# A change to a kernel

A Trainium2 kernel in raw Bass. Each change is traced through the code before it is run; then its result is given, and at the end why.

## The inputs

From the reference program:

~~~python
kernel_name = 'mk_lm_tower_d2_tok_ids256_r4_230e69'
~~~

The reference program's inputs, by name, type and shape:

~~~text
x: int32 [2, 1024]
L0_tok_W: float32 [50257, 64]
L0_attn_Wq: float32 [64, 64]
L0_attn_Wkv: float32 [128, 64]
L0_attn_Wproj: float32 [64, 64]
L0_attn_bproj: float32 [64]
L0_ffn_ln1_w: float32 [64]
L0_ffn_ln2_w: float32 [64]
L0_ffn_wq: float32 [64, 64]
L0_ffn_wk: float32 [32, 64]
L0_ffn_wv: float32 [32, 64]
L0_ffn_wo: float32 [64, 64]
L0_ffn_router_w: float32 [8, 64]
L0_ffn_w1: float32 [8, 170, 64]
L0_ffn_w2: float32 [8, 64, 170]
L0_ffn_w3: float32 [8, 170, 64]
L1_attn_u_w: float32 [192, 64]
L1_attn_u_b: float32 [192]
L1_attn_v_w: float32 [192, 64]
L1_attn_v_b: float32 [192]
L1_attn_o_w: float32 [64, 192]
L1_attn_o_b: float32 [64]
L1_attn_t_w: float32 [64, 64]
L1_attn_t_b: float32 [64]
L1_attn_pos_w: float32 [8, 1]
L1_attn_pos_b: float32 [8]
L1_attn_rpe_lw: float32 [3, 8, 8]
L1_attn_rpe_lb: float32 [3, 8]
L1_attn_out_w: float32 [192, 8]
L1_attn_out_b: float32 [192]
L1_ffn_weight: float32 [64, 64]
L1_ffn_bias: float32 [64]
~~~

## The kernel

This version passes the check below. Parts that the changes do not touch are left out, as marked.

~~~python
from contextlib import ExitStack
import numpy as np
import concourse.bass as bass
from concourse import mybir
F32 = mybir.dt.float32
F32R = mybir.dt.float32r
BF16 = mybir.dt.bfloat16
I32 = mybir.dt.int32
ALU = mybir.AluOpType
ACT = mybir.ActivationFunctionType
AXX = mybir.AxisListType.X
P = 128
B, N, C = 2, 1024, 64
NT = N // P
H1 = 8
NH, NKV, HD = 4, 2, 16
NE, HID = 8, 170
# ... lines 18 to 22 left out
L = N // 2
NB = N // L
NW = 3
WINDOW = {(0, 0): 0, (0, 1): 1, (1, 0): 2, (1, 1): 0}
NU = L // 2 // P
NM = L // P
NK = L // P
CONSTANTS = {n: i + 1 for i, n in enumerate(("geo_zero", "geo_ones", "va1_ones", "va2_zero", "va2_ones", "wst_zero",
# ... lines 31 to 36 left out
TERMS_Q = [0, 0, 0, 1, 1, 2]
TERMS_K = [0, 1, 2, 0, 1, 0]
MROW = 16 * len(TERMS_Q)
KROWS = MROW + 3
TOPK_OFF = float(NE)
LAG = 4
GSLOTS = LAG + 1
ALL_PAIRS = 4 * NPAIR
DOWNS = {(n, n3): [] for n in range(ALL_PAIRS) for n3 in range(3)}
for _n in range(LAG, ALL_PAIRS):
    if _n < 2 * LAG:
        DOWNS[_n, 1] += [m for m in (2 * (_n - LAG) - 1,) if m >= 0]
        DOWNS[_n, 2] += [2 * (_n - LAG)]
# ... lines 50 to 67 stand in the diff
               ("wo2", P), ("v3", 2 * D1), ("u3", 2 * D1), ("o3", 3 * P), ("t3", P), ("w4", P),
               ("bproj", P), ("ub", 2 * D1), ("vb", 2 * D1), ("ob", P), ("tb", P), ("b4", P), ("ln2", P),
               ("ln1", 1), ("mask_c", P), ("mask_k", 16), ("eidx", P), ("enum", P)):
    WCOLS[_n] = (_at, _at + _w)
    _at += _w
WTOT = _at
RCOLS = {}
_at = 0
for _n, _w in (("lag", 2 * P), ("ones", P), ("l0", P), ("l1", P), ("l2", P), ("pw", 1), ("pb", 1), ("b0", 1), ("b1", 1),
               ("b2", 1), ("outw", NW * D1), ("alt", NM * 2)):
# ... lines 78 to 87 left out
def spread(v, dim, n):
    v = v.unsqueeze(dim)
    shape = list(v.shape)
    shape[dim] = n
    return v.broadcast_to(shape)
def build(nc, idx, emb, pe, wpack, rpack, epack, ident, bfc, rope, tm, tu, tk, scr_q, scr_k, out):
    with ExitStack() as ctx:
        def sb(name, shape, dt=F32):
            return ctx.enter_context(nc.sbuf_tensor(name, shape, dt))
        def sem(name):
            return ctx.enter_context(nc.semaphore(name))
        ps = ctx.enter_context(nc.psum_tensor("ps", [P, 8, 512], F32))
        idx_s = sb("idx_s", [P, NT * B], I32)
        w = sb("w", [P, WTOT])
        rp = sb("rp", [P, RTOT])
        ew = sb("ew", [P, ETOT - NSPLIT])
        idt = sb("idt", [P, P])
        bfc_s = sb("bfc_s", [P, 3 * P + B * NPAIR * P], BF16)
        arena = sb("arena", [P, 2 * NT * N])
        tu_s = sb("tu_s", [P, 2, NU, L])
        tk_s = sb("tk_s", [P, 2, NK, L // 2])
        h = sb("h", [P, NT, B, C])
        xc = sb("xc", [P, NT, B, C])
        sq = sb("sq", [P, NT, B, C])
        x1 = sb("x1", [P, NT, B, C])
        xT = sb("xT", [P, N])
        st = sb("st", [P, 12, NT * B])
        rw = sb("rw", [P, 8, NT * B * NE])
        def W(name, lo=0, hi=None):
            a, b = WCOLS[name]
            return w[:, a + lo:(b if hi is None else a + hi)]
# ... lines 119 to 121 left out
        def E(name, lo=0, hi=None):
            a, b = ECOLS[name]
            return ew[:, a - NSPLIT + lo:(b if hi is None else a + hi) - NSPLIT]
        def EP(piece, name, lo, hi):
            a = ECOLS[name][0]
            return piece[:, a + lo:a + hi]
        mask_ts, mask_st, ident_b = bfc_s[:, 0:P], bfc_s[:, P:2 * P], bfc_s[:, 2 * P:3 * P]
# ... lines 129 to 131 left out
        def plan(region, *parts):
            at, views = 0, []
            for shape, dt in parts:
                cols = int(np.prod(shape)) // (2 if dt == BF16 else 1)
                v = region[:, at:at + cols]
                at += cols
                v = v if dt == F32 else v.bitcast(dt)
                names = ["a", "b", "c", "d"][:len(shape)]
                if len(shape) > 1:
                    v = v.rearrange("p (%s) -> p %s" % (" ".join(names), " ".join(names)),
                                    **dict(zip(names[1:], shape[1:])))
# ... lines 143 to 152 stand in the diff
        zacc = (xc[:].rearrange("p j b c -> p (j b c)"), sq[:].rearrange("p j b c -> p (j b c)"))
        us, vs, osp, prd = plan(arena, ([NT, 384], F32), ([NT, 384], F32), ([NB * NK, 2, 384], F32), ([4, 2, 384], F32))
        _, yT3 = plan(arena, ([NT, 384], F32), ([NT, 3, P], F32))
        gt2 = sb("gt2", [P, P])
        af = sb("af", [P, NK, 2, NW, D1])
        afx = sb("afx", [P, 2, NW, D1])
# ... lines 159 to 166 stand in the diff
        with ExitStack() as experts:
            e_hi, e_lo, xs = (experts.enter_context(nc.sbuf_tensor(n, sh, F32R)) for n, sh in (
                ("e_hi", [P, NSPLIT]), ("e_lo", [P, NSPLIT]), ("xs", [P, B, N])))
        share = sb("share", [P, 2 * NSPLIT + B * N])
        pe_s, va1, kf1, qf1, qr, kr_, gt, rh, geo = plan(
            share, ([NT, C], F32), ([NT, 132], F32), ([NT, B, C], F32), ([N], F32), ([N], F32), ([N], F32),
            ([2, L], F32), ([4, 2 * P], F32), ([2, NM, 32], F32))
        kr = kr_[0:64]
        veo, y3, ssum = plan(share, ([2, NB, NU, 384], F32), ([2, 384], F32), ([2 * NB, 2, 384], F32))
# ... lines 176 to 180 left out
        def S(name):
            if name not in names:
                names[name] = sem(name)
            return names[name]
        def mm(o, l, r, start=True, stop=True, **kw):
            return nc.tensor.matmul(o, l, r, start=start, stop=stop, **kw)
        block = ctx.enter_context(nc.Block())
        @block.sync
        def _(sp):
            sp.dma_start(idx_s[:], idx).then_inc(ld_idx, 16)
            sp.dma_start(rp[:], rpack).then_inc(ld_rp, 16)
            sp.dma_start(idt[:], ident).then_inc(ld_id, 16)
            sp.dma_start(pe_s[:], pe).then_inc(ld_pe, 16)
            sp.dma_start(w[:], wpack).then_inc(ld_w, 16)
            sp.dma_start(rope_s[:], rope).then_inc(ld_rope, 16)
            sp.dma_start(bfc_s[:], bfc).then_inc(ld_bf, 16)
            sp.wait_ge(gathered[0], 8 * NT * B)
            sp.wait_ge(gathered[1], 8 * NT * B)
            for s in range(2):
                sp.dma_start(tm_s[:, s], tm[s]).then_inc(ld_m, 16)
            sp.dma_start(ew[:], epack[:, NSPLIT:ETOT]).then_inc(ld_e, 16)
# ... lines 202 to 228 stand in the diff
                             sq[:, 4 * a:4 * a + 4].rearrange("p j b c -> p (j b c)")).then_inc(S("stored"), 16)
            sp.wait_ge(S("stored"), 32)
        @block.gpsimd
        def _(pool):
            def step(ins):
                chain[0] += 1
                ins.then_inc(pool_chain, 1)
                pool.wait_ge(pool_chain, chain[0])
# ... lines 237 to 248 left out
            nc.gpsimd.memset(va2[:], 0.0).then_inc(S("constants"), 1)
            pool.wait_ge(S("constants"), CONSTANTS["va2_zero"])
            nc.gpsimd.memset(va2[:, :, :, :, HD:HD + 1], 1.0).then_inc(S("constants"), 1)
# ... lines 252 to 255 left out
            nc.gpsimd.memset(kst[MROW:KROWS], 1.0).then_inc(S("constants"), 1)
# ... lines 257 to 268 left out
            nc.gpsimd.tensor_tensor(veo[:, 1, 1], vs[:, 4:6], vs[:, 6:8], ALU.subtract).then_inc(S("odd"), 1)
            for n in range(NB * NK):
                kt, i = n // NB, n % NB
                for o in range(NB):
                    q = NB * n + o
                    pool.wait_ge(S("prd"), q + 1)
                    if i == 0:
                        dst = osp[:, o * NK + kt]
                    else:
                        dst = ssum[:, (kt % 2) * NB + o]
# ... lines 279 to 281 left out
                    nc.gpsimd.tensor_tensor(dst[:, 0], p1[:, 0], p1[:, 1], ALU.subtract).then_inc(S("part"), 1)
                    nc.gpsimd.tensor_tensor(dst[:, 1], p2[:, 0], p2[:, 1], ALU.add).then_inc(S("part"), 1)
        @block.tensor
        def _(pe):
            def transposes(src, banks, ready, done, values=(1, 2)):
                for j in range(NT):
                    if j % 4 == 0:
                        pe.wait_ge(ready, values[j // 4])
                    ins = nc.tensor.transpose(ps[:, banks + j // 4, (j % 4) * P:(j % 4 + 1) * P],
                                              src[:, j].rearrange("p b c -> p (b c)"), idt[:])
                    if j % 4 == 3:
                        ins.then_inc(done, 1)
# ... lines 294 to 305 left out
            for i in range(LAYERS + 1):
                pe.wait_ge(S("r_sq"), i + 1)
                mm(ps[:, 0, 0:2 * P], RP("ones"), rh[:, 1]).then_inc(S("r_ss"), 1)
                if i < LAYERS:
                    pe.wait_ge(S("r_act"), i + 1)
                    mm(ps[:, 1, 0:2 * P], RP("l%d" % i), rh[:, 3]).then_inc(S("r_lin"), 1)
# ... lines 312 to 316 left out
            for c in range(2):
                pe.wait_ge(S(("xT1_lo", "xT1_hi")[c]), 1)
                mm(ps[:, 4 + c], W("q1"), xT[:, c * 512:(c + 1) * 512]).then_inc(S("q1"), 1)
            pe.wait_ge(S("r_act"), LAYERS + 1)
            nc.tensor.transpose(ps[:, 7, 0:P], rh[:, 3, 0:P], idt[:])
            nc.tensor.transpose(ps[:, 7, P:2 * P], rh[:, 3, P:2 * P], idt[:]).then_inc(S("r_T"), 1)
            KVB = (0, 1, 2, 3)
            for j in range(NT):
                mm(ps[:, KVB[j // 2], (j % 2) * 256:(j % 2 + 1) * 256], xT[:, j * P:(j + 1) * P], W("kv1")).then_inc(S("kv1"), 1)
            keep_warm(6, 6)
            pe.wait_ge(S("constants"), CONSTANTS["va1_ones"])
            for j in range(NT):
# ... lines 329 to 331 left out
                ins = mm(ps[:, 6, 0:P + 1], kf1[:, j].rearrange("p b c -> p (b c)"), va1[:, j, 0:P + 1],
# ... lines 333 to 336 left out
            for j in range(NT):
                ins = mm(ps[:, j // 2, (j % 2) * 256:(j % 2) * 256 + 144], qf1[:, j * P:(j + 1) * P], cbd[:])
# ... lines 339 to 341 left out
            transposes(sq, 4, S("attn1"), S("T1b"))
# ... lines 343 to 345 left out
            for s in range(2):
                for q in range(NM):
                    ins = mm(ps[32 * q:32 * q + 32, 4 + s], geo[:, s, q, :], tm_s[:, s, q, :], tile_position=(0, 32 * q))
                ins.then_inc(S("gf"), 1)
            for q in range(NM):
                a = RCOLS["alt"][0] + 2 * q
                ins = mm(ps[32 * q:32 * q + 32, 6, 0:2], geo[:, 0, q, :], rp[:, a:a + 2], tile_position=(0, 32 * q))
            ins.then_inc(S("gf"), 1)
            pe.wait_ge(S("gt_done"), 4)
            def transfer(n, bank):
                lhs = gt2[:] if n == 2 * NK else gt[:, 1 - n % 2, n // 2 * P:(n // 2 + 1) * P]
                for x in range(2):
                    ins = mm(ps[:, bank + x, 0:288], lhs, RP("outw")[:, x * 288:(x + 1) * 288])
# ... lines 359 to 364 left out
            transposes(sq, 2, S("n2"), S("T2"))
            for name, bank, rows in (("q2", 4, P), ("q2r", 6, P), ("k2", 0, 64), ("k2r", 2, 64)):
                for c in range(2):
                    if name == "q2":
                        pe.wait_ge(S(("xT2_lo", "xT2_hi")[c]), 1)
                    ins = mm(ps[0:rows, bank + c], W(name), xT[:, c * 512:(c + 1) * 512])
                ins.then_inc(S("qk2"), 1)
            pe.wait_ge(S("qrot"), 1)
            for j in range(NT):
                ins = mm(ps[:, 4, j * 64:(j + 1) * 64], xT[:, j * P:(j + 1) * P], W("v2"))
            ins.then_inc(S("v2"), 1)
            pe.wait_ge(S("krot"), 1)
            for n in range(EARLY_AF, 2 * NK + 1):
                transfer(n, 2 * (n - EARLY_AF))
            pe.wait_ge(S("stacks0"), 12 * 16)
# ... lines 380 to 469 stand in the diff
                pe.wait_ge(S("fhl"), 2 * half + 2)
                for b in range(B):
                    bank = (0, 4)[b] + half
                    for j in range(4 * half, 4 * half + 4):
                        ins = nc.tensor.transpose(ps[:, bank, (j % 4) * P:(j % 4 + 1) * P],
                                                  fhl[:, j, b].rearrange("p q c -> p (q c)"), idt[:])
                    ins.then_inc(S("Te"), 1)
            pe.wait_ge(S("e_split"), 2)
            pe.wait_ge(S("xs_lo"), B)
            for b in range(B):
                pe.wait_ge(S("xs_hi"), b + 1)
                for j in range(NT):
                    o = ps[:, 6, (j * B + b) * 8:(j * B + b + 1) * 8]
                    mm(o, xs[:, b, j * P:(j + 1) * P], EP(e_hi, "rt", 0, 8), start=True, stop=False)
                    ins = mm(o, xs[:, b, j * P:(j + 1) * P], EP(e_lo, "rt", 0, 8), start=False, stop=True)
# ... lines 485 to 487 left out
            def up(t, pr, n3):
# ... lines 489 to 495 left out
                for m, name in enumerate(("w1", "w3")):
                    o = ps[:, 2 * (n % 3) + m]
                    mm(o, EP(e_hi, name, tile * P, (tile + 1) * P), rhs, start=True, stop=False)
                    ins = mm(o, EP(e_lo, name, tile * P, (tile + 1) * P), rhs, start=False, stop=True)
                ins.then_inc(S("up"), 1)
            def down(t, pr):
# ... lines 502 to 507 left out
                mm(ps[:, 7], selw(b, pr), wst[:, hf * 512:(hf + 1) * 512]).then_inc(S("wbp"), 1)
                pe.wait_ge(S("gated"), 3 * (n + 1))
                o = ps[:, 6]
                for k in range(2):
                    e = 2 * pr + k
                    mm(o[64 * k:64 * k + 64], E("w2m", e * 64, (e + 1) * 64), gh[:, n % GSLOTS, k, :], start=True, stop=False,
                       tile_position=(0, 64 * k), skip_group_check=True)
                mm(o, E("w2r", pr * P, (pr + 1) * P), gh[:, n % GSLOTS, 2, :], start=False, stop=True,
                   skip_group_check=True).then_inc(S("down"), 1)
            def experts_out(t):
# ... lines 518 to 521 left out
                for j in range(4 * hf, 4 * hf + 4):
                    ins = mm(ps[:, hf, (j % 4) * P + b * 64:(j % 4) * P + b * 64 + 64], zacc[b][:, j * P:(j + 1) * P], E("ii"))
# ... lines 524 to 542 left out
            def uv(n):
                tile = n % NT
                at = (tile // 4) * L + (1 - tile // 2 % 2) * (L // 2) + tile % 2 * P
                bank = 4 + n % 4 if n < NT else tile
                mm(ps[:, bank, 0:384], xT[:, at:at + P], W(("v3", "u3")[n // NT])).then_inc(S("uv"), 1)
# ... lines 548 to 617 left out
        def _(act):
            chain = [0]
            def step(ins):
                chain[0] += 1
                ins.then_inc(act_chain, 1)
                act.wait_ge(act_chain, chain[0])
            def evac(bank, done_wait, value, out_sem, scale=None):
                act.wait_ge(done_wait, value)
                if scale is None:
                    nc.scalar.copy(xT[:, 0:512], ps[:, bank]).then_inc(out_sem, 1)
                else:
                    nc.scalar.activation(xT[:, 0:512], ps[:, bank], ACT.Copy, scale=scale).then_inc(out_sem, 1)
            def squares(i, src):
                for a in range(2):
                    act.wait_ge(S("centred"), 2 * i + a + 1)
                    nc.scalar.activation(sq[:, 4 * a:4 * a + 4], src[:, 4 * a:4 * a + 4], ACT.Square).then_inc(S("squared"), 1)
# ... lines 634 to 640 left out
            nc.scalar.activation(rh[:, 0], RP("lag"), ACT.Identity, scale=RP("pw"), bias=RP("pb")).then_inc(S("r_h"), 1)
            for i in range(LAYERS):
# ... lines 643 to 645 left out
                nc.scalar.activation(rh[:, 2], ps[:, 0, 0:2 * P], ACT.Sqrt, scale=1.0 / R).then_inc(S("r_rms"), 1)
# ... lines 647 to 652 left out
            nc.scalar.activation(rh[:, 2], ps[:, 0, 0:2 * P], ACT.Sqrt, scale=1.0 / R).then_inc(S("r_rms"), 1)
            evac(2, S("T1"), 1, S("xT1_lo"))
            next_function(ACT.Exp)
            act.wait_ge(S("qmin"), 1)
            nc.scalar.activation(qf1[:], tmp[:], ACT.Exp).then_inc(S("qexp"), 1)
            for a in range(2):
                act.wait_ge(S("kmin"), a + 1)
                nc.scalar.activation(kf1[:, 4 * a:4 * a + 4], kf1[:, 4 * a:4 * a + 4], ACT.Exp).then_inc(S("kexp"), 1)
            for a in range(2):
                act.wait_ge(S("kf1"), a + 1)
                nc.scalar.copy(va1[:, 4 * a:4 * a + 4, 0:P].rearrange("p j (b c) -> p j b c", b=B),
# ... lines 664 to 666 left out
            for s in range(2):
                act.wait_ge(S("gf"), s + 1)
                nc.scalar.copy(gt[:, s], ps[:, 4 + s]).then_inc(S("gt_done"), 1)
            nc.scalar.copy(gt2[:, 1:P], ps[:, 4, 1:P]).then_inc(S("gt_done"), 1)
            act.wait_ge(S("gf"), 3)
            nc.scalar.copy(gt2[:, 0:1], ps[:, 6, 0:1]).then_inc(S("gt_done"), 1)
            def af_copy(n, bank):
                act.wait_ge(S("afp"), n + 1)
                dst = afx[:, 1] if n == 2 * NK else af[:, n // 2, n % 2]
                nc.scalar.copy(dst.rearrange("p d c -> p (d c)").rearrange("p (x c) -> p x c", x=2),
                               ps[:, bank:bank + 2, 0:288]).then_inc(S("af_done"), 1)
# ... lines 678 to 686 left out
            next_function(ACT.Exp)
            evac(2, S("T2"), 1, S("xT2_lo"), scale=W("ln1"))
            act.wait_ge(S("gf"), 3)
            act.wait_ge(S("qrot"), 2)
            nc.scalar.copy(pieces_q[:, 0], qr[:]).then_inc(S("rounded"), 1)
            act.wait_ge(S("qrot"), 3)
            nc.scalar.copy(pieces_k[0:64, 0], kr[:]).then_inc(S("rounded"), 1)
            act.wait_ge(S("rest"), 1)
            nc.scalar.copy(pieces_q[:, 1], tmp[:]).then_inc(S("rounded"), 1)
            act.wait_ge(S("rest"), 2)
            nc.scalar.copy(pieces_k[0:64, 1], qf1[0:64]).then_inc(S("rounded"), 1)
            act.wait_ge(S("v2"), 1)
            act.wait_ge(S("constants"), CONSTANTS["va2_ones"])
            nc.scalar.copy(va2[:, :, :, :, 0:HD],
                           ps[:, 4].rearrange("p (j b k d) -> p j b k d", j=NT, b=B, k=NKV)).then_inc(S("va2"), 1)
            for n in range(EARLY_AF, 2 * NK + 1):
# ... lines 703 to 725 stand in the diff
            act.wait_ge(S("mean_squares"), NORMS["var2b"])
            nc.scalar.activation(st[:, 3], st[:, 2], ACT.Sqrt).then_inc(S("roots"), 1)
            next_function(ACT.Exp)
            for b in range(B):
                act.wait_ge(S("Te"), b + 1)
                nc.scalar.copy(xs[:, b, 0:512], ps[:, (0, 4)[b]]).then_inc(S("xs_lo"), 1)
            act.wait_ge(S("lmax"), 1)
            nc.scalar.activation(rw[:, 1], rw[:, 0], ACT.Exp).then_inc(S("lexp"), 1)
            next_function(ACT.Silu)
            for n in range(ALL_PAIRS):
                for n3 in range(3):
# ... lines 737 to 741 left out
                    for d in DOWNS[n, n3]:
# ... lines 743 to 745 left out
                        nc.scalar.copy(wb[:, d % 2], ps[:, 7]).then_inc(S("wb"), 1)
                if n == LAG - 1:
                    act.wait_ge(S("wT"), 1)
                    act.wait_ge(S("constants"), CONSTANTS["wst_zero"])
                    nc.scalar.copy(wst[0:96], ps[0:96, 6:8].rearrange("p a t -> p (a t)")).then_inc(S("wst"), 1)
# ... lines 751 to 756 left out
            nc.scalar.copy(xT[:, 0:L // 2], ps[:, 2, 0:L // 2][:, ::-1]).then_inc(S("xT3_lo"), 1)
            nc.scalar.copy(xT[:, L // 2:L], ps[:, 2, L // 2:L]).then_inc(S("xT3_lo"), 1)
            def y_columns(n):
                act.wait_ge(S("yTp"), n + 1)
                src = ps[:, 4 + n % 2, 0:384].rearrange("p (c t) -> p c t", c=3)
                nc.scalar.copy(yT3[:, n], src[:, :, ::-1] if n % 2 else src).then_inc(S("yT3"), 1)
            for n in range(2 * NT):
                act.wait_ge(S("uv_read"), n + 1)
                dst = (vs if n < NT else us)[:, n % NT]
                nc.scalar.activation(dst, dst, ACT.Silu).then_inc(S("uv_silu"), 1)
            next_function(ACT.Sqrt)
            for unit in range(NB * NU):
# ... lines 769 to 771 left out
                nc.scalar.copy(tmp[:, 0:384], ps[:, 2 * (unit % 2), 0:384]).then_inc(S("inv_even"), 1)
# ... lines 773 to 780 left out
            nc.scalar.activation(st[:, 3], st[:, 2], ACT.Sqrt, scale=1.0 / D1).then_inc(S("roots"), 1)
# ... lines 782 to 792 left out
        def _(dve):
            V = nc.vector
            chain = [0]
            def step(ins):
                chain[0] += 1
                ins.then_inc(dve_chain, 1)
                dve.wait_ge(dve_chain, chain[0])
            def evac(bank, done_wait, value, out_sem, scale=None):
                dve.wait_ge(done_wait, value)
                if scale is None:
                    V.tensor_copy(xT[:, 512:N], ps[:, bank]).then_inc(out_sem, 1)
                else:
                    V.tensor_scalar(xT[:, 512:N], ps[:, bank], scale, None, ALU.mult).then_inc(out_sem, 1)
# ... lines 806 to 832 left out
            def scale_rows(dst, src, k, done):
                for a in range(2):
                    V.tensor_tensor(half3(dst, a), half3(src, a), spread(hst(k, a), 2, C), ALU.mult).then_inc(done, 1)
# ... lines 836 to 863 left out
            def embed(a):
# ... lines 865 to 867 left out
                js = slice(4 * a, 4 * a + 4)
# ... lines 869 to 884 left out
            for d in range(NW):
# ... lines 886 to 888 left out
                V.tensor_tensor(geo[:, 1, :, d * GR:d * GR + R], plus, minus, ALU.subtract).then_inc(S("geo_done"), 1)
# ... lines 890 to 895 left out
            for a in range(2):
                g = slice(8 * a, 8 * a + 8)
# ... lines 898 to 907 left out
            den = rw[:, 0].rearrange("p (j g) -> p j g", g=16)
            for a in range(2):
                js = slice(4 * a, 4 * a + 4)
                dve.wait_ge(S("nd1"), a + 1)
                step(V.tensor_scalar(den[:, js], nd[:, js, P:144], 1e-6, None, ALU.max))
                step(V.reciprocal(den[:, js], den[:, js]))
                V.tensor_tensor(sq[:, js].rearrange("p j b (g d) -> p j (b g) d", d=8),
                                nd[:, js, 0:P].rearrange("p j (g d) -> p j g d", d=8),
                                spread(den[:, js], 3, 8), ALU.mult).then_inc(S("attn1"), 1)
# ... lines 917 to 928 left out
            scale_rows(sq, x1, 7, S("n2"))
            evac(3, S("T2"), 2, S("xT2_hi"), scale=W("ln1"))
            dve.wait_ge(ld_rope, 16)
            dve.wait_ge(S("qk2"), 1)
            step(V.tensor_tensor(qr[:], ps[:, 4:6].rearrange("p a t -> p (a t)"), rope_s[:, 0], ALU.mult))
            dve.wait_ge(S("qk2"), 2)
            V.tensor_tensor(tmp[:], ps[:, 6:8].rearrange("p a t -> p (a t)"), rope_s[:, 1], ALU.mult).then_inc(S("qrot"), 1)
# ... lines 936 to 939 left out
            step(V.tensor_tensor(kr[:], ps[0:64, 0:2].rearrange("p a t -> p (a t)"), rope_s[0:64, 0], ALU.mult))
            V.tensor_tensor(tmp[0:64], ps[0:64, 2:4].rearrange("p a t -> p (a t)"), rope_s[0:64, 1], ALU.mult).then_inc(S("krot"), 1)
# ... lines 942 to 944 left out
            for n, (x, pcs, t) in enumerate(((qr[:], pieces_q, tmp[:]), (kr[:], pieces_k[0:64], qf1[0:64]))):
                dve.wait_ge(S("rounded"), n + 1)
                V.tensor_tensor(t, x, pcs[:, 0], ALU.subtract).then_inc(S("rest"), 1)
            for n, (pcs, t) in enumerate(((pieces_q, tmp[:]), (pieces_k[0:64], qf1[0:64]))):
                dve.wait_ge(S("rounded"), n + 3)
                V.tensor_tensor(pcs[:, 2], t, pcs[:, 1], ALU.subtract).then_inc(S("k_pieces"), 1)
            dve.wait_ge(S("k_pieces"), 2)
            dve.wait_ge(ld_e, 32)
            dve.wait_ge(S("af_done"), 2 * NK + 2)
# ... lines 954 to 1001 stand in the diff
                V.tensor_tensor(half2(x1, a), half2(x1, a), ps[:, 2 + a], ALU.add).then_inc(S("centred"), 1)
            square_sums(2)
            V.tensor_scalar(st[:, 2], st[:, 1], 1.0 / C, 1e-6, ALU.mult, ALU.add).then_inc(S("mean_squares"), 1)
            dve.wait_ge(S("roots"), NORMS["rms2b"])
            step(V.reciprocal(st[:, 4], st[:, 3]))
            for a in range(2):
                step(V.tensor_tensor(half3(xc, a), half3(x1, a), spread(hst(4, a), 2, C), ALU.mult))
                step(V.tensor_tensor(halfj(xc, a), halfj(xc, a), spread(W("ln2"), 1, 4), ALU.mult))
                hi, lo = (fhl[:, 4 * a:4 * a + 4, :, q, :].rearrange("p j b c -> p (j b) c") for q in range(2))
                V.tensor_copy(hi.bitcast(F32R), half3(xc, a)).then_inc(S("fhl"), 1)
                dve.wait_ge(S("fhl"), 2 * a + 1)
                V.tensor_tensor(lo, half3(xc, a), hi, ALU.subtract).then_inc(S("fhl"), 1)
            for b in range(B):
                dve.wait_ge(S("Te"), 3 + b)
                V.tensor_copy(xs[:, b, 512:N], ps[:, (1, 5)[b]]).then_inc(S("xs_hi"), 1)
            step(V.tensor_tensor(flat2(h), flat2(h), flat2(x1), ALU.add))
            g3 = lambda k: rw[:, k].rearrange("p (g e) -> p g e", e=NE)
# ... lines 1019 to 1022 left out
            step(V.tensor_reduce(st[:, 5], lg, AXX, ALU.max))
            V.tensor_tensor(g3(0), lg, each(st[:, 5]), ALU.subtract).then_inc(S("lmax"), 1)
# ... lines 1025 to 1035 left out
            step(V.tensor_reduce(st[:, 6], g3(1), AXX, ALU.add))
            step(V.reciprocal(st[:, 6], st[:, 6]))
            step(V.tensor_tensor(g3(2), g3(1), each(st[:, 6]), ALU.mult))
            for k in range(2):
                probs = g3(2 + k)
                step(V.tensor_reduce(st[:, 7 + k], probs, AXX, ALU.max))
# ... lines 1042 to 1044 left out
                step(V.tensor_reduce(st[:, 9], g3(4), AXX, ALU.min))
# ... lines 1046 to 1068 left out
            V.tensor_tensor(pieces_w[2], r16, pieces_w[1], ALU.subtract).then_inc(S("wpc"), 1)
# ... lines 1070 to 1080 left out
            V.tensor_copy(xT[:, L:L + L // 2], ps[:, 3, 0:L // 2][:, ::-1]).then_inc(S("xT3_hi"), 1)
            V.tensor_copy(xT[:, L + L // 2:N], ps[:, 3, L // 2:L]).then_inc(S("xT3_hi"), 1)
            def uv_bias(n):
                dve.wait_ge(S("uv"), n + 1)
                bank = 4 + n % 4 if n < NT else n % NT
                dst = (vs if n < NT else us)[:, n % NT]
                V.tensor_tensor(dst, ps[:, bank, 0:384], W("vb" if n < NT else "ub"), ALU.add).then_inc(S("uv_read"), 1)
# ... lines 1088 to 1091 left out
            V.tensor_tensor(veo[:, 1, 0], vs[:, 0:2], vs[:, 2:4], ALU.subtract).then_inc(S("even"), 1)
# ... lines 1093 to 1101 left out
            for n in range(NB * NK):
                kt, i = n // NB, n % NB
                dve.wait_ge(S("spec"), n + 1)
                pcs = ps[:, 2 * (n % 4):2 * (n % 4) + 2, 0:384].rearrange("p s (b c) -> p s b c", b=B)
# ... lines 1106 to 1125 left out
            for unit in range(NB * NU):
# ... lines 1127 to 1131 left out
                V.tensor_tensor(y3[:, 1], tmp[:, 0:384], odd, ALU.subtract).then_inc(S("inv_read"), 1)
                dve.wait_ge(S("inv_read"), unit + 1)
                at = 4 * (unit // NU) + unit % NU
                V.tensor_tensor(y3[:, 0], y3[:, 0], us[:, at], ALU.mult).then_inc(S("y3"), 1)
                V.tensor_tensor(y3[:, 1], y3[:, 1], us[:, at + NU], ALU.mult).then_inc(S("y3"), 1)
            for a in range(2):
                dve.wait_ge(S("o3"), a + 1)
                V.tensor_tensor(half2(xc, a), half2(xc, a), ps[:, 6 + a], ALU.subtract).then_inc(S("d3"), 1)
# ... lines 1140 to 1160 left out
            for a in range(2):
                dve.wait_ge(S("o4"), a + 1)
                V.tensor_tensor(half2(sq, a), half2(h, a), ps[:, 4 + a], ALU.add).then_inc(S("final"), 1)
# ... lines 1164 to 1193 left out
def kernel(**inputs):
# ... lines 1195 to 1208 left out
    def put(name, m):
        lo, hi = WCOLS[name]
        wp[:m.shape[0], lo:hi] = m.reshape(m.shape[0], -1)
    rows = lambda v, n=1: np.broadcast_to(np.tile(v, n)[None], (P, v.size * n))
# ... lines 1213 to 1242 left out
    def rput(name, m):
        lo, hi = RCOLS[name]
        rp[:, lo:hi] = m
    groups = P // R
    side = np.arange(L, dtype=f32).reshape(NM, P)
    lag = np.zeros((2 * groups, P), f32)
    lag[:NW * 2 * NM] = np.concatenate([mid + sign * side for mid in (0, L, -L) for sign in (1, -1)])
# ... lines 1250 to 1260 left out
    ow = np.zeros((NM, 32, NW, D1), f32)
# ... lines 1262 to 1267 left out
    for name, key in (("w1", "L0_ffn_w1"), ("w3", "L0_ffn_w3")):
        src = a[key]
        t = np.zeros((12, P, C), f32)
        for pr in range(NPAIR):
            for k in range(2):
                t[3 * pr + k] = src[2 * pr + k, :P]
                t[3 * pr + 2, 64 * k:64 * k + REM] = src[2 * pr + k, P:]
# ... lines 1275 to 1291 left out
    for b in range(B):
        for pr in range(NPAIR):
            for k in range(2):
                for pc in range(3):
                    c0 = 3 * P + (b * NPAIR + pr) * P + 64 * k
                    bfc[32 * pc + b * NE + 2 * pr + k, c0:c0 + 64] = 1.0
    bfc = bfc.astype(ml_dtypes.bfloat16)
    idx = np.ascontiguousarray(a["x"].reshape(B, NT, P).transpose(2, 1, 0).reshape(P, NT * B))
    arrays = {"idx": idx, "emb": np.ascontiguousarray(a["L0_tok_W"]), "pe": positions(), "wpack": wp, "rpack": rp,
# ... lines 1301 to 1307 stand in the diff
    r = _run(nc, [arrays], core_ids=[0])
    o = r.results[0]["out"]
    return np.ascontiguousarray(np.asarray(o).reshape(P, NT, B, C).transpose(2, 1, 0, 3).reshape(B, N, C))
~~~

## The check

Each version is built for the chip and then run in the instruction-level simulator with its race detector on. The run must end, and the outputs must be finite and agree with the reference within bounds. A version can fail by a data race, a semaphore race, a deadlock, NaN or inf, wrong values, a read of memory that it has not written, or a refusal by the build. The simulator fills memory that was never written with NaN and refuses most reads of bytes that still belong to an earlier tile.

## Change 1, to the kernel above

~~~diff
--- before.py
+++ after.py
@@ -50,18 +50,20 @@
     else:
         DOWNS[_n, 2] += [_n - 1]
 DOWNS[ALL_PAIRS - 1, 2].append(ALL_PAIRS - 1)
-ROW_CHUNKS = [(hh, i, c) for hh in range(NH) for i in range(NT) for c in range(i // 4 + 1)]
-EARLY = 12
-WIDE = len(ROW_CHUNKS) + EARLY
+UNITS = [(0, 0), (1, 0), (0, 1), (1, 1)]
+ROWS = [(u, hh, i, k) for u, (b, c) in enumerate(UNITS) for hh in range(NH) for i in range(4 * c, 4 * c + 4)
+        for k in range(c + 1)]
+COLS = [(u, j, pair) for u, (b, c) in enumerate(UNITS) for j in range(4 * c + 4) for pair in range(2)]
+ITEMS = [(u, j) for u, j, pair in COLS if pair == 0]
+ROWS_UP_TO = [sum(r[0] <= u for r in ROWS) for u in range(4)]
+ITEMS_UP_TO = [sum(r[0] <= u for r in ITEMS) for u in range(4)]
+WIDE = 34
+PAUSE_ROWS = 81
+MAX_BANK = (7, 7, 6, 7)
 def row_bank(n):
     return n % 6 if n < WIDE else n % 2
 def row_free(n):
-    return n - 5 if n < WIDE + 2 else n - 1
-def col_heads(j):
-    return [(hh,) for hh in range(NH)] if j < 4 else [(0, 1), (2, 3)]
-COL_STEPS = [(j, heads) for j in range(NT) for heads in col_heads(j)]
-def col_steps(b, j):
-    return b * len(COL_STEPS) + sum(len(col_heads(i)) for i in range(j + 1))
+    return 1 + max([m for m in range(n) if row_bank(m) == row_bank(n)], default=-1)
 WCOLS = {}
 _at = 0
 for _n, _w in (("q1", P), ("kv1", 2 * P), ("proj1", P), ("q2", P), ("q2r", P), ("k2", 64), ("k2r", 64), ("v2", 64),
@@ -143,10 +145,10 @@
                 views.append(v)
             assert at <= region.shape[1], (at, region.shape)
             return views
-        qst, kst, yT, pt = plan(arena, ([B * NH, N], BF16), ([B * NKV, N], BF16), ([B, N], F32), ([2, NH, N], F32))
-        _, _, _, pieces_q, pieces_k, e_raw = plan(arena, ([B * NH, N], BF16), ([B * NKV, N], BF16), ([B, N], F32),
+        qst, kst, yT, pt = plan(arena, ([2, B * NH, 512], BF16), ([B * NKV, N], BF16), ([B, N], F32), ([4, NH, 512], F32))
+        _, _, _, pieces_q, pieces_k, e_raw = plan(arena, ([2, B * NH, 512], BF16), ([B * NKV, N], BF16), ([B, N], F32),
                                                   ([3, N], BF16), ([3, N], BF16), ([NSPLIT], F32))
-        _, _, rope_s, tm_s = plan(arena, ([B * NH, N], BF16), ([B * NKV, N], BF16), ([2, N], F32), ([2, NM, L], F32))
+        _, _, rope_s, tm_s = plan(arena, ([2, B * NH, 512], BF16), ([B * NKV, N], BF16), ([2, N], F32), ([2, NM, L], F32))
         fhl, sil, gh, wb, zp_ = plan(arena, ([NT, B, P], F32), ([2, 512], F32), ([GSLOTS, 3, 512], F32),
                                      ([2, 512], F32), ([2, 512], F32))
         fhl = fhl.rearrange("p j b (q c) -> p j b q c", q=2)
@@ -159,8 +161,8 @@
         cbd = sb("cbd", [P, 144])
         tmp = sb("tmp", [P, N])
         va2 = sb("va2", [P, NT, B, NKV, 32])
-        mrow = sb("mrow", [32, 3, P], BF16)
-        mtmp = sb("mtmp", [32, P])
+        mrow = sb("mrow", [16, 2, 3, P], BF16)
+        mtmp = sb("mtmp", [16, P])
         wpc = sb("wpc", [P, NT, 3, 32], BF16)
         unused = sb("unused", [1, 16])
         wst = sb("wst", [P, N], BF16)
@@ -202,27 +204,30 @@
             sp.wait_ge(S("gf"), 3)
             sp.dma_start(e_raw, epack[:, 0:NSPLIT]).then_inc(ld_e, 16)
             sp.wait_ge(S("k_pieces"), 1)
-            sp.dma_start(scr_q.rearrange("s p t -> p s t"), pieces_q).then_inc(S("scr_q_written"), 16)
+            for c in range(2):
+                sp.dma_start(scr_q[:, c].rearrange("s p t -> p s t"), pieces_q[:, :, c * 512:(c + 1) * 512]).then_inc(
+                    S("scr_q_written"), 16)
             sp.wait_ge(S("k_pieces"), 2)
             sp.dma_start(scr_k.rearrange("s p t -> p s t"), pieces_k[0:64]).then_inc(S("scr_k_written"), 16)
-            for b in range(B):
-                sp.wait_ge(S("scr_q_written"), 16)
+            sp.wait_ge(S("scr_q_written"), 32)
+            for c in range(2):
                 for n, pc in enumerate(TERMS_Q):
-                    sp.dma_start(qst[16 * n:16 * n + 16, b * NH:(b + 1) * NH],
-                                 scr_q[pc, b * 64:(b + 1) * 64].rearrange("(g d) t -> d g t", d=HD)).then_inc(S("stacks%d" % b), 16)
-                sp.wait_ge(S("scr_k_written"), 16)
-                for n, pc in enumerate(TERMS_K):
-                    sp.dma_start(kst[16 * n:16 * n + 16, b * NKV:(b + 1) * NKV],
-                                 scr_k[pc, b * 32:(b + 1) * 32].rearrange("(g d) t -> d g t", d=HD)).then_inc(S("stacks%d" % b), 16)
+                    sp.dma_start(qst[16 * n:16 * n + 16, c],
+                                 scr_q[pc, c].rearrange("(g d) t -> d g t", d=HD)).then_inc(S("stacks%d" % c), 16)
+                if c == 0:
+                    sp.wait_ge(S("scr_k_written"), 16)
+                    for n, pc in enumerate(TERMS_K):
+                        sp.dma_start(kst[16 * n:16 * n + 16], scr_k[pc].rearrange("(g d) t -> d g t", d=HD)).then_inc(
+                            S("stacks0"), 16)
             for s in range(2):
                 sp.dma_start(tu_s[:, s], tu[s]).then_inc(ld_u, 16)
             for s in range(2):
                 sp.dma_start(tk_s[:, s], tk[s]).then_inc(ld_k, 16)
-            for b in range(B):
-                sp.wait_ge(S("max_pieces"), b + 1)
+            for u, (b, c) in enumerate(UNITS):
+                sp.wait_ge(S("max_pieces"), u + 1)
                 for pc in range(3):
-                    sp.dma_start(qst[MROW + pc:MROW + pc + 1, b * NH:(b + 1) * NH, :],
-                                 mrow[:, pc, :]).then_inc(S("max_rows"), 16)
+                    sp.dma_start(qst[MROW + pc:MROW + pc + 1, c, b * NH:(b + 1) * NH],
+                                 mrow[:, u % 2, pc, :]).then_inc(S("max_rows"), 16)
             for a in range(2):
                 sp.wait_ge(S("final"), a + 1)
                 sp.dma_start(out[:, a * 512:(a + 1) * 512],
@@ -380,90 +385,90 @@
             pe.wait_ge(S("constants"), CONSTANTS["k_ones"])
             pe.wait_ge(S("af_done"), 2 * NK + 2)
             pe.wait_ge(ld_bf, 16)
-            def score_rows(b, n):
-                hh, i, c = ROW_CHUNKS[n]
-                n += b * len(ROW_CHUNKS)
-                if n >= 6:
-                    pe.wait_ge(S("max_read"), row_free(n))
-                bank = row_bank(n)
-                wd = min(512, (i + 1) * P - c * 512)
-                last = c == i // 4
-                ins = mm(ps[:, bank, 0:wd], qst[0:MROW, b * NH + hh, i * P:(i + 1) * P],
-                         kst[0:MROW, b * NKV + hh // 2, c * 512:c * 512 + wd], start=True, stop=not last)
-                if last:
-                    ins = mm(ps[:, bank, wd - P:wd], ident_b, mask_ts, start=False, stop=True)
-                ins.then_inc(S("rows"), 1)
-            def score_cols(b, step_n):
-                j, heads = COL_STEPS[step_n]
-                n = b * len(COL_STEPS) + step_n
-                if n < 2:
-                    pe.wait_ge(S("max_read"), WIDE - 2 + 2 * n)
-                else:
+            rows_at = [0]
+            def rows_to(end):
+                for n in range(rows_at[0], min(end, len(ROWS))):
+                    u, hh, i, k = ROWS[n]
+                    b, c = UNITS[u]
+                    if n == ROWS_UP_TO[1]:
+                        pe.wait_ge(S("stacks1"), 6 * 16)
+                    if row_free(n):
+                        pe.wait_ge(S("max_read"), row_free(n))
+                    wd = min(512, (i + 1) * P - k * 512)
+                    last = k == c
+                    o = ps[:, row_bank(n), 0:wd]
+                    ins = mm(o, qst[0:MROW, c, b * NH + hh, (i - 4 * c) * P:(i - 4 * c + 1) * P],
+                             kst[0:MROW, b * NKV + hh // 2, k * 512:k * 512 + wd], start=True, stop=not last)
+                    if last:
+                        ins = mm(o[:, wd - P:wd], ident_b, mask_ts, start=False, stop=True)
+                    ins.then_inc(S("rows"), 1)
+                    rows_at[0] = n + 1
+            def max_transpose(u):
+                pe.wait_ge(S("max_all"), u + 1)
+                if u >= 2:
+                    pe.wait_ge(S("yT"), u - 1)
+                nc.tensor.transpose(ps[0:16, MAX_BANK[u], 0:P], rw[:, u, 0:16], idt[:]).then_inc(S("maxT"), 1)
+            def score_cols(n):
+                u, j, pair = COLS[n]
+                b, c = UNITS[u]
+                if n == 0:
+                    pe.wait_ge(S("max_read"), WIDE)
+                if n >= 2:
                     pe.wait_ge(S("exp_done"), n - 1)
-                bank = 2 + 2 * (n % 2)
+                if (j, pair) == (0, 0):
+                    pe.wait_ge(S("max_rows"), 48 * (u + 1))
+                lo = max(j * P, c * 512)
+                diag = lo == j * P
                 for x in range(2):
-                    c, hh = (x, heads[0]) if len(heads) == 1 else (1, heads[x])
-                    lo = max(j * P, c * 512)
-                    diag = lo == j * P
-                    ins = mm(ps[:, bank + x, lo - c * 512:512], kst[0:KROWS, b * NKV + hh // 2, j * P:(j + 1) * P],
-                             qst[0:KROWS, b * NH + hh, lo:(c + 1) * 512], start=True, stop=not diag)
+                    o = ps[:, 2 + 2 * (n % 2) + x, lo - c * 512:512]
+                    ins = mm(o, kst[0:KROWS, b * NKV + pair, j * P:(j + 1) * P],
+                             qst[0:KROWS, c, b * NH + 2 * pair + x, lo - c * 512:512], start=True, stop=not diag)
                     if diag:
-                        ins = mm(ps[:, bank + x, lo - c * 512:lo - c * 512 + P], ident_b, mask_st, start=False, stop=True)
+                        ins = mm(o[:, 0:P], ident_b, mask_st, start=False, stop=True)
                 ins.then_inc(S("cols"), 1)
-            def weighted(b, j, c):
-                if c < j // 4:
-                    return
-                pe.wait_ge(S("exp_done"), col_steps(b, j))
-                if b == 1 and j == 0:
-                    pe.wait_ge(S(("yT_lo", "yT_hi")[c]), 1)
-                lo = max(j * P, c * 512)
+            def weighted(v):
+                u, j = ITEMS[v]
+                b, c = UNITS[u]
+                pe.wait_ge(S("exp_done"), 2 * (v + 1))
+                if j == 0 and u >= 2:
+                    pe.wait_ge(S("yT"), u - 1)
+                lo = max(j * P, c * 512) - c * 512
                 for hh in range(NH):
-                    ins = mm(ps[32 * hh:32 * hh + 32, 6 + c, lo - c * 512:512], va2[:, j, b, hh // 2, :],
-                             pt[:, j % 2, hh, lo:(c + 1) * 512], start=(j == 0), stop=(j == 4 * c + 3),
-                             tile_position=(0, 32 * hh))
-                if c == 1:
-                    ins.then_inc(S("pv"), 1)
-            def y_transposes(b, half):
-                pe.wait_ge(S(("yT_lo", "yT_hi")[half]), b + 1)
-                for j in range(4 * half, 4 * half + 4):
-                    ins = nc.tensor.transpose(ps[:, half, (j % 4) * P:(j % 4 + 1) * P], yT[:, b, j * P:(j + 1) * P], idt[:])
+                    ins = mm(ps[32 * hh:32 * hh + 32, 6 + u % 2, lo:512], va2[:, j, b, hh // 2, :],
+                             pt[:, v % 4, hh, lo:512], start=(j == 0), stop=(j == 4 * c + 3), tile_position=(0, 32 * hh))
+                ins.then_inc(S("pv"), 1)
+            def y_transposes(u):
+                b, c = UNITS[u]
+                pe.wait_ge(S("yT"), u + 1)
+                if u >= 2:
+                    pe.wait_ge(S("yn"), u - 1)
+                for j in range(4 * c, 4 * c + 4):
+                    ins = nc.tensor.transpose(ps[:, u % 2, (j % 4) * P:(j % 4 + 1) * P], yT[:, b, j * P:(j + 1) * P], idt[:])
                 ins.then_inc(S("yTT"), 1)
-            for n in range(len(ROW_CHUNKS)):
-                score_rows(0, n)
-            pe.wait_ge(S("stacks1"), 12 * 16)
-            for n in range(EARLY // 2):
-                score_rows(1, n)
-            pe.wait_ge(S("max_all"), 1)
-            nc.tensor.transpose(ps[0:32, 6, 0:P], rw[:, 0, 0:32], idt[:]).then_inc(S("maxT"), 1)
-            for n in range(EARLY // 2, EARLY):
-                score_rows(1, n)
-            todo = list(range(EARLY, len(ROW_CHUNKS)))
-            pe.wait_ge(S("max_rows"), 48)
+            rows_to(ROWS_UP_TO[0] + 6)
+            max_transpose(0)
+            rows_to(WIDE)
+            max_transpose(1)
             pe.wait_ge(S("va2"), 1)
-            for b in range(B):
-                for n, (j, heads) in enumerate(COL_STEPS):
-                    score_cols(b, n)
-                    for _ in range(min(2, len(todo))):
-                        score_rows(1, todo.pop(0))
-                    if b == 0 and n == len(COL_STEPS) - 4:
-                        pe.wait_ge(S("max_all"), 2)
-                        nc.tensor.transpose(ps[0:32, 0, 0:P], rw[:, 1, 0:32], idt[:]).then_inc(S("maxT"), 1)
-                    if j >= 1 and heads[-1] == 1:
-                        weighted(b, j - 1, 0)
-                    if j >= 1 and heads[-1] == 3:
-                        weighted(b, j - 1, 1)
-                    if b == 1 and j == 1 and heads[-1] == 3:
-                        pe.wait_ge(S("max_pieces"), 2)
-                        y_transposes(0, 0)
-                        y_transposes(0, 1)
-                    if b == 1 and j == 6 and heads[-1] == 3:
-                        pe.wait_ge(S("yn"), 1)
-                        y_transposes(1, 0)
-                weighted(b, NT - 1, 1)
-                if b == 0:
-                    pe.wait_ge(S("max_rows"), 96)
-            y_transposes(1, 1)
-            transposes(sq, 4, S("yn"), S("T2b"), values=(2, 3))
+            for n, (u, j, pair) in enumerate(COLS):
+                if n and u != COLS[n - 1][0] and u == 2:
+                    weighted(ITEMS_UP_TO[1] - 1)
+                    max_transpose(2)
+                    rows_to(PAUSE_ROWS)
+                score_cols(n)
+                rows_to(rows_at[0] + 2)
+                if (u, j, pair) == (2, 4, 1):
+                    max_transpose(3)
+                v = n // 2
+                if pair == 1 and v >= 1 and v - 1 != ITEMS_UP_TO[1] - 1:
+                    weighted(v - 1)
+                if u == 3 and pair == 1 and j in (2, 4, 6):
+                    if j == 2:
+                        pe.wait_ge(S("max_pieces"), 4)
+                    y_transposes(j // 2 - 1)
+            weighted(len(ITEMS) - 1)
+            y_transposes(3)
+            transposes(sq, 4, S("yn"), S("T2b"), values=(2, 4))
             projection("xT2b", "wo2", 2, S("o2"))
             keep_warm(28, 7)
             for half in range(2):
@@ -703,23 +708,22 @@
                 af_copy(n, 2 * (n - EARLY_AF))
             act.wait_ge(S("af_done"), 1)
             nc.scalar.copy(afx[:, 0], af[:, 0, 0]).then_inc(S("af_done"), 1)
-            for b in range(B):
-                for step_n, (j, heads) in enumerate(COL_STEPS):
-                    n = b * len(COL_STEPS) + step_n
-                    act.wait_ge(S("cols"), n + 1)
-                    if b * NT + j >= 2 and heads[0] == 0:
-                        act.wait_ge(S("pv"), b * NT + j - 1)
-                    bank = 2 + 2 * (n % 2)
-                    if len(heads) == 1:
-                        dst = pt[:, j % 2, heads[0], j * P:N]
-                        src = ps[:, bank:bank + 2].rearrange("p a t -> p (a t)")[:, j * P:N]
-                    else:
-                        dst = pt[:, j % 2, heads[0]:heads[1] + 1, j * P:N]
-                        src = ps[:, bank:bank + 2, j * P - 512:512]
-                    nc.scalar.activation(dst, src, ACT.Exp, scale=HD ** -0.5).then_inc(S("exp_done"), 1)
-                    if (j, heads[-1]) == (5, NH - 1):
-                        act.wait_ge(S("pv"), b * NT + 4)
-                        nc.scalar.copy(yT[:, b, 0:512], ps[:, 6]).then_inc(S("yT_lo"), 1)
+            def take_sums(u):
+                b, c = UNITS[u]
+                act.wait_ge(S("pv"), ITEMS_UP_TO[u])
+                nc.scalar.copy(yT[:, b, c * 512:(c + 1) * 512], ps[:, 6 + u % 2]).then_inc(S("yT"), 1)
+            for n, (u, j, pair) in enumerate(COLS):
+                v, c = n // 2, UNITS[u][1]
+                act.wait_ge(S("cols"), n + 1)
+                if v >= 4 and pair == 0:
+                    act.wait_ge(S("pv"), v - 3)
+                lo = max(j * P, c * 512) - c * 512
+                bank = 2 + 2 * (n % 2)
+                nc.scalar.activation(pt[:, v % 4, 2 * pair:2 * pair + 2, lo:512], ps[:, bank:bank + 2, lo:512],
+                                     ACT.Exp, scale=HD ** -0.5).then_inc(S("exp_done"), 1)
+                if (j, pair) == (1, 1) and u >= 1:
+                    take_sums(u - 1)
+            take_sums(3)
             next_function(ACT.Sqrt)
             evac(4, S("T2b"), 1, S("xT2b_lo"))
             squares(2, x1)
@@ -954,48 +958,37 @@
             V.tensor_copy(e_hi[:], e_raw).then_inc(S("e_split"), 1)
             dve.wait_ge(S("e_split"), 1)
             V.tensor_tensor(e_lo[:], e_raw, e_hi[:].bitcast(F32), ALU.subtract).then_inc(S("e_split"), 1)
-            def maxima(b):
-                mx = rw[:, b, 0:32]
-                m2 = rw[:, 2 + b, 0:32]
-                for n, (hh, i, c) in enumerate(ROW_CHUNKS):
-                    n += b * len(ROW_CHUNKS)
+            for u in range(4):
+                mx, m2 = rw[:, u, 0:16], rw[:, 4 + u, 0:16]
+                for n, (ru, hh, i, k) in enumerate(ROWS):
+                    if ru != u:
+                        continue
                     dve.wait_ge(S("rows"), n + 1)
-                    wd = min(512, (i + 1) * P - c * 512)
-                    dst = (mx if c == 0 else m2)[:, hh * NT + i:hh * NT + i + 1]
-                    V.tensor_reduce(dst, ps[:, row_bank(n), 0:wd], AXX, ALU.max).then_inc(S("max_read"), 1)
-                at = (b + 1) * len(ROW_CHUNKS)
-                dve.wait_ge(S("max_read"), at)
-                a3 = mx.rearrange("p (h i) -> p h i", i=NT)[:, :, 4:NT]
-                b3 = m2.rearrange("p (h i) -> p h i", i=NT)[:, :, 4:NT]
-                step(V.tensor_tensor(a3, a3, b3, ALU.max))
+                    wd = min(512, (i + 1) * P - k * 512)
+                    col = 4 * hh + i % 4
+                    V.tensor_reduce((mx if k == 0 else m2)[:, col:col + 1], ps[:, row_bank(n), 0:wd], AXX,
+                                    ALU.max).then_inc(S("max_read"), 1)
+                dve.wait_ge(S("max_read"), ROWS_UP_TO[u])
+                if UNITS[u][1] == 1:
+                    step(V.tensor_tensor(mx, mx, m2, ALU.max))
                 V.tensor_scalar(mx, mx, -1.0, None, ALU.mult).then_inc(S("max_all"), 1)
-                dve.wait_ge(S("maxT"), b + 1)
-                if b == 1:
-                    dve.wait_ge(S("max_rows"), 48)
-                bank = 6 if b == 0 else 0
-                step(V.tensor_copy(mrow[:, 0], ps[0:32, bank, 0:P]))
-                step(V.tensor_tensor(mtmp[:], ps[0:32, bank, 0:P], mrow[:, 0], ALU.subtract))
-                step(V.tensor_copy(mrow[:, 1], mtmp[:]))
-                V.tensor_tensor(mrow[:, 2], mtmp[:], mrow[:, 1], ALU.subtract).then_inc(S("max_pieces"), 1)
-            maxima(0)
-            maxima(1)
-            def divide(b, js):
-                y = ps[:, 0:2].rearrange("p a (j h d) -> p (a j) h d", j=4, h=NH)[:, js]
-                dn = rw[:, 4 + b, 0:32].rearrange("p (j h) -> p j h", h=NH)[:, js]
+                dve.wait_ge(S("maxT"), u + 1)
+                if u >= 2:
+                    dve.wait_ge(S("max_rows"), 48 * (u - 1))
+                pcs, src = mrow[:, u % 2], ps[0:16, MAX_BANK[u], 0:P]
+                step(V.tensor_copy(pcs[:, 0], src))
+                step(V.tensor_tensor(mtmp[:], src, pcs[:, 0], ALU.subtract))
+                step(V.tensor_copy(pcs[:, 1], mtmp[:]))
+                V.tensor_tensor(pcs[:, 2], mtmp[:], pcs[:, 1], ALU.subtract).then_inc(S("max_pieces"), 1)
+            for u, (b, c) in enumerate(UNITS):
+                dve.wait_ge(S("yTT"), u + 1)
+                js = slice(4 * c, 4 * c + 4)
+                y = ps[:, u % 2].rearrange("p (j h d) -> p j h d", j=4, h=NH)
+                dn = rw[:, 4 + b, 16 * c:16 * c + 16].rearrange("p (j h) -> p j h", h=NH)
                 step(V.tensor_copy(dn, y[:, :, :, HD]))
                 step(V.reciprocal(dn, dn))
                 V.tensor_tensor(sq[:, js, b, :].rearrange("p j (h d) -> p j h d", d=HD), y[:, :, :, 0:HD],
                                 spread(dn, 3, HD), ALU.mult).then_inc(S("yn"), 1)
-            dve.wait_ge(S("pv"), NT)
-            V.tensor_copy(yT[:, 0, 512:N], ps[:, 7]).then_inc(S("yT_hi"), 1)
-            dve.wait_ge(S("yTT"), 2)
-            divide(0, slice(0, NT))
-            dve.wait_ge(S("yTT"), 3)
-            divide(1, slice(0, 4))
-            dve.wait_ge(S("pv"), 2 * NT)
-            V.tensor_copy(yT[:, 1, 512:N], ps[:, 7]).then_inc(S("yT_hi"), 1)
-            dve.wait_ge(S("yTT"), 4)
-            divide(1, slice(4, NT))
             evac(5, S("T2b"), 2, S("xT2b_hi"))
             for a in range(2):
                 dve.wait_ge(S("o2"), a + 1)
@@ -1301,7 +1294,7 @@
               "epack": ep, "ident": np.eye(P, dtype=f32), "bfc": bfc, "rope": rope_tables(), "tm": tm, "tu": tu, "tk": tk}
     nc = _bacc.Bacc("TRN2", target_bir_lowering=False, num_devices=1)
     args = {n: nc.dram_tensor(n, v.shape, mybir.dt.from_np(v.dtype), kind="ExternalInput").ap() for n, v in arrays.items()}
-    args["scr_q"] = nc.dram_tensor("scr_q", (3, P, N), BF16, kind="Internal").ap()
+    args["scr_q"] = nc.dram_tensor("scr_q", (3, 2, P, N // 2), BF16, kind="Internal").ap()
     args["scr_k"] = nc.dram_tensor("scr_k", (3, 64, N), BF16, kind="Internal").ap()
     args["out"] = nc.dram_tensor("out", (P, NT * B * C), F32, kind="ExternalOutput").ap()
     build(nc, **args)
~~~

### Trace

1. The diff in order.
- Tables: ROWS, COLS, ITEMS, WIDE=34, PAUSE_ROWS=81, MAX_BANK, and a new `row_free`.
- Arena: qst becomes [2, 8, 512], pt becomes [4, NH, 512].
- mrow gets two slots of 16 partitions, mtmp gets 16 partitions.
- sync: scr_q goes in two DMAs, stacks0 has 12, stacks1 has 6, and `max_rows` has four groups of three.
- PE: `rows_to`, `max_transpose`, `score_cols`, `weighted`, `y_transposes`.
- ACT: `take_sums`, and exp per pair.
- DVE: maxima over four units, then four divides.
- Host: the scr_q shape.

2. Counts. ROWS per unit are 16, 16, 32, 32, so ROWS_UP_TO = 16, 32, 64, 96. COLS are 8, 8, 16, 16 (48). ITEMS_UP_TO = 4, 8, 16, 24.

3. Space and aliasing. qst is 2·8·512 bf16, equal to 8·1024. pt is 4·4·512 = 8192 fp32, equal to 2·4·1024. The later arena views keep their offsets. mrow grows from 768 to 1536 bytes per partition, which is small. pt covers the pieces and e_raw. The pieces reach DRAM before the stacks are read, and e_raw is consumed by DVE before its first row maximum, so the first exp is behind both.

4. Stacks. `scr_q_written` is awaited at 32, the full total of two DMAs. stacks0 holds 6 q and 6 k DMAs, and `pe.wait_ge(S("stacks0"), 12 * 16)` is its full total. Rows 0..31 use c=0 for both batches, all from stacks0. Row 32 is the first with c=1 and waits stacks1 at 96 = 6·16. Group g runs over 8 = b·4+h for q and 4 = b·2+kv for k, matching the indices.

5. Row banks. Row 6 uses bank 0 and waits max_read 1. Row 33 uses bank 3 and waits 28. Row 34 uses bank 0, last used by row 30, and waits 31. Row 36 waits 35. Every bank is read before reuse.

6. Does PE deadlock with DVE over the maxima? Rows 0..21 need max_read 16, available before DVE waits maxT 1. The first transpose needs max_all 1. Rows 22..33 need at most 28, inside unit 1. The second transpose needs max_all 2. `score_cols(0)` waits max_read 34, and DVE gets into unit 2 after maxT 2. After COLS 0..15, rows_at is 66, so max_all 3 (64 rows) is reachable. The third transpose precedes `rows_to(81)`. Rows 81..95 are all issued by n=23, and the fourth transpose is at n=25. No cycle.

7. Banks 6 and 7. Transposes 0 and 1 write bank 7. DVE's steps finish reading the first before max_all 2. Unit 1 sums into bank 7 only after its exp, which follows `max_rows` 96 and so the second read. Transpose 2 writes bank 6 after yT 1, copied by ACT at n=11. Transpose 3 writes bank 7 after yT 2, copied at n=19 with pv 8, which comes from `weighted(7)` issued before `score_cols(16)`. Unit 3's `weighted` also follows `max_rows` 192. These orders hold.

8. Score columns and pt. Columns n alternate banks 2,3 and 4,5 and wait exp_done n-1, covering column n-2. At v=4 ACT waits pv 1 before reusing pt slot 0; at v=23 it waits pv 20. `weighted(3)` is issued at n=9, `weighted(15)` at n=33 and `weighted(23)` at the end, each with exp_done 2(v+1). Item j=0 starts at column 0 in every unit, so each bank is fully written. The four heads occupy separate quadrants, so their starts do not clear one another's bits, as the Trainium skill's PSUM page describes.

9. y path. Transposes at unit 3, j=2, 4, 6 and the end use banks 0, 1, 0, 1. The first waits max_pieces 4, after every row read. Units 2 and 3 wait yn 1 and 2 for their banks. T2b takes values (2, 4): units 0 and 1 fill j 0..3 for both batches, units 2 and 3 the rest. dn uses rw[:, 4+b], after the maxima are finished.

10. Maximum rows: layout. Column 4·hh + i%4 becomes partition 4·hh+i%4 after the transpose. A [16,128] source fills [1,4,512] in head and token order. Slot reuse at u=2 waits max_rows 48 behind maxT 3, and at u=3 waits 96 behind maxT 4.

11. Can the increments of one group satisfy another group's wait on `max_rows`? Sync waits `max_pieces` u+1, then issues three DMAs, each `.then_inc(S("max_rows"), 16)`, with no wait for the previous three. The old DVE code had `if b == 1: dve.wait_ge(S("max_rows"), 48)` before writing pieces, so group 1 was issued only after group 0 landed. The new guard is `if u >= 2`. For u=1 DVE waits only maxT 2.

12. Does another chain order group 1 after group 0? maxT 2 comes from `max_transpose(1)`, waiting only max_all 2. It is issued before the columns loop, thus before `pe.wait_ge(S("max_rows"), 48)` at column 0. That gives max_pieces 2 with no dependence on max_rows 48. Six DMAs can be in flight on one semaphore, and PE's ≥48 can be met by, say, 32 from group 0 plus 16 from group 1. The Trainium skill's DMA page says completion is not FIFO per issuing engine, and that two in-flight DMAs sharing a semaphore let a wait pass before the earlier one lands. PE would then read qst partitions 96..98 of unit 0 while a write may be pending.

13. Are later groups open too? Group 2 needs maxT 3, issued after PE passed max_rows 96 at column 8. Group 3 needs maxT 4, after PE passed 144 at column 16. Both are closed. Only the 48 threshold is open.

14. Weighing. Counts, banks and progress close on the printed lines. The one open place is the `max_rows` ≥48 wait, reachable by increments of two unordered groups. In simulated time the sixteen reductions of unit 1 likely separate the groups, so values would probably be right, but an order-based detector should object. It is named first as a semaphore race, with the data race on qst behind it. The residual doubt is whether the detector treats one sync queue as ordered.

Verdict before the run: it fails with a semaphore race (chance of passing: 30 in 100).

### Result

The version failed with a semaphore race.

~~~text
SemaphoreRace: PE (I-557) waits for semaphore $123 max_rows >= 48, which can be met by SP (I-96) (incremented it to 16), SP (I-97) (incremented it to 32), SP (I-98) (incremented it to 48) and also by SP (I-98) (incremented it to 48), SP (I-100) (incremented it to 64), SP (I-101) (incremented it to 80): on hardware the wait may pass after either.
~~~

## Trying a fix

Steps 11 and 12 found this: PE's wait for `max_rows` >= 48 is the one in `score_cols`. SP I-96 to I-98 are unit 0's three DMAs; I-100 and I-101 belong to unit 1. Sync must let each group land before issuing the next, keeping both `mrow` slots.

~~~diff
--- before.py
+++ after.py
@@ -226,4 +226,6 @@
             for u, (b, c) in enumerate(UNITS):
                 sp.wait_ge(S("max_pieces"), u + 1)
+                if u:
+                    sp.wait_ge(S("max_rows"), 48 * u)
                 for pc in range(3):
                     sp.dma_start(qst[MROW + pc:MROW + pc + 1, c, b * NH:(b + 1) * NH],
~~~

Every increment of group u now follows the full 48·u of the earlier groups, so the PE waits at 48, 96 and 144 and the DVE waits at 48 and 96 have one set of increments each. Sync waits only for DMAs already issued, so no cycle arises. No buffer or count changes. The remaining risk is a fault hidden behind this one, in the banks, `pt` slots or left-out lines; the recounted orders show none. Chance of passing: 86 in 100.

The patched version passed the check.

The run confirms that the added `sp.wait_ge(S("max_rows"), 48 * u)` removes the semaphore race; the patched version was not run on a chip. The patch cures the fault. It gives up the overlap between unit 1's DMAs and unit 0's, though both `mrow` slots stay. For units 2 and 3 it adds no order, since PE has already passed 96 and 144 by then. A semaphore of its own for each unit's three DMAs, with the waits moved to it, should also remove the race and keep that overlap.

## Why change 1 failed

A wait on a shared count is safe from a later increment that is ordered after the wait, or after the increments which the wait counted. Before the change DVE's own wait for 48, ahead of writing batch 1's pieces, gave the second order. A chip could be harmed: by the Trainium skill's DMA page completion is not FIFO per issuing engine, so PE could read unit 0's maximum rows before they land.

The trace in hindsight. The verdict before the run was right. Steps 11 and 12 decided it: the missing guard for u=1, then no other chain from group 0 to group 1. The message settles the doubt about sync's queue: the checker does not take its DMAs as complete in order. Step 14's "values would probably be right" is a guess about timing that no run shows. Step 12 also names a possible early read of `qst`; the patched version closes it, since group 1 is issued only after group 0 has landed.

To carry over. When DMA groups that share one cumulative semaphore get a second buffer, check for each threshold that no later group can be issued before the earlier group's full count has been observed. A relaxed reuse guard may have been the only thing keeping them apart.
